# A change to a kernel

A Trainium2 kernel in Tile for eight cores. Each change is traced through the code before it is run; then its result is given, and at the end why.

## The reference

~~~python
import numpy as np
import jax
import jax.numpy as jnp
def _softmax(x, axis=-1):
    return jax.nn.softmax(x, axis=axis)
def _gelu(x):
    return jax.nn.gelu(x, approximate=True)
def _silu(x):
    return jax.nn.silu(x)
def _sigmoid(x):
    return jax.nn.sigmoid(x)
def _layernorm(x, axis=-1, eps=1e-05):
    m = jnp.mean(x, axis=axis, keepdims=True)
    v = jnp.var(x, axis=axis, keepdims=True)
    return (x - m) / jnp.sqrt(v + eps)
def _scatter_add(tgt, idx, src, axis=0):
    return tgt.at[idx].add(src)
def _segment_sum(src, seg, n):
    return jax.ops.segment_sum(src, seg, n)
kernel_name = 'mk_seq_preln_d1_jaxref_r2_1cf509'
def setup_float32(seed: int=0):
    np.random.seed(seed)
    _w = jnp.asarray
    def _L0_attn_setup():
        import jax, jax.numpy as jnp
        import numpy as np
        key = jax.random.key(0)
        ks = jax.random.split(key, 5)
        B, S, D = (2, 1024, 512)
        scale = 0.02
        return {'x': jax.random.normal(ks[0], (B, S, D), dtype=jnp.float32), 'q_proj_weight': jax.random.normal(ks[1], (D, D), dtype=jnp.float32) * scale, 'k_proj_weight': jax.random.normal(ks[2], (D, D), dtype=jnp.float32) * scale, 'v_proj_weight': jax.random.normal(ks[3], (D, D), dtype=jnp.float32) * scale, 'o_proj_weight': jax.random.normal(ks[4], (D, D), dtype=jnp.float32) * scale}
    _L0_attn_in = _L0_attn_setup()
    def _L0_ffn_setup():
        import jax, jax.numpy as jnp
        import numpy as np
        FP8_MAX = 448.0
        def quant_fp8(x):
            amax = jnp.max(jnp.abs(x)).astype(jnp.float32)
            scale = jnp.minimum(FP8_MAX / jnp.maximum(amax, 1e-12), FP8_MAX)
            x_fp8 = jnp.clip(x * scale, -FP8_MAX, FP8_MAX).astype(jnp.float8_e4m3fn)
            return (x_fp8, 1.0 / scale)
        key = jax.random.key(0)
        k1, k2, k3 = jax.random.split(key, 3)
        B, S, IN, OUT = (4, 4096, 512, 512)
        input = jax.random.normal(k1, (B, S, IN), dtype=jnp.float32)
        bound = 1.0 / np.sqrt(IN)
        weight = jax.random.uniform(k2, (OUT, IN), dtype=jnp.float32, minval=-bound, maxval=bound)
        bias = jax.random.uniform(k3, (OUT,), dtype=jnp.float32, minval=-bound, maxval=bound)
        return {'input': input, 'weight': weight, 'bias': bias}
    _L0_ffn_in = _L0_ffn_setup()
    _d = {'L0_attn_x': _L0_attn_in['x'], 'L0_attn_q_proj_weight': _L0_attn_in['q_proj_weight'], 'L0_attn_k_proj_weight': _L0_attn_in['k_proj_weight'], 'L0_attn_v_proj_weight': _L0_attn_in['v_proj_weight'], 'L0_attn_o_proj_weight': _L0_attn_in['o_proj_weight'], 'L0_ffn_weight': _L0_ffn_in['weight'], 'L0_ffn_bias': _L0_ffn_in['bias']}
    _x0 = _d['L0_attn_x']
    _d['L0_attn_x'] = jax.random.normal(jax.random.fold_in(jax.random.key(0), 1), (8, 1024, 512), dtype=_x0.dtype)
    del _x0
    return _d
def reference_float32(L0_attn_x, L0_attn_q_proj_weight, L0_attn_k_proj_weight, L0_attn_v_proj_weight, L0_attn_o_proj_weight, L0_ffn_weight, L0_ffn_bias):
    def _L0_attn_ref(x, q_proj_weight, k_proj_weight, v_proj_weight, o_proj_weight):
        import jax, jax.numpy as jnp
        import numpy as np
        num_heads = 16
        B, S, d_in = x.shape
        d_k = q_proj_weight.shape[0]
        head_size = d_k // num_heads
        def split_heads(t):
            return t.reshape(B, S, num_heads, head_size).transpose(0, 2, 1, 3)
        q = split_heads(jnp.einsum('bsd,kd->bsk', x, q_proj_weight))
        k = split_heads(jnp.einsum('bsd,kd->bsk', x, k_proj_weight))
        v = split_heads(jnp.einsum('bsd,kd->bsk', x, v_proj_weight))
        scale = jnp.float32(head_size) ** (-0.5)
        scores = jnp.einsum('bhtc,bhkc->bhtk', q, k) * scale
        causal = jnp.tril(jnp.ones((S, S), dtype=bool))
        scores = jnp.where(causal, scores, -jnp.inf)
        attn = jax.nn.softmax(scores, axis=-1)
        out = jnp.einsum('bhtk,bhkc->bhtc', attn, v)
        out = out.transpose(0, 2, 1, 3).reshape(B, S, d_k)
        return jnp.einsum('bsv,dv->bsd', out, o_proj_weight)
    def _L0_ffn_ref(input, weight, bias):
        import jax, jax.numpy as jnp
        import numpy as np
        FP8_MAX = 448.0
        def quant_fp8(x):
            amax = jnp.max(jnp.abs(x)).astype(jnp.float32)
            scale = jnp.minimum(FP8_MAX / jnp.maximum(amax, 1e-12), FP8_MAX)
            x_fp8 = jnp.clip(x * scale, -FP8_MAX, FP8_MAX).astype(jnp.float8_e4m3fn)
            return (x_fp8, 1.0 / scale)
        prev_shape = input.shape
        x2d = input.reshape(-1, weight.shape[1])
        w_fp8, w_scale = quant_fp8(weight)
        x_fp8, x_scale = quant_fp8(x2d)
        acc = jnp.matmul(x_fp8.astype(jnp.float32), w_fp8.astype(jnp.float32).T)
        out2d = (acc * (x_scale * w_scale) + bias).astype(jnp.bfloat16)
        out = out2d.reshape(*prev_shape[:-1], weight.shape[0]).astype(input.dtype)
        return out
    x = L0_attn_x
    x = x + _L0_attn_ref(_layernorm(x, axis=-1), L0_attn_q_proj_weight, L0_attn_k_proj_weight, L0_attn_v_proj_weight, L0_attn_o_proj_weight)
    x = x + _L0_ffn_ref(_layernorm(x, axis=-1), L0_ffn_weight, L0_ffn_bias)
    return x
_drawn_inputs = setup_float32
def setup_float32(seed=0):
    import zlib
    import numpy as np
    out = dict(_drawn_inputs(seed))
    spreads = {}
    factors = {'L0_attn_q_proj_weight': 8.0,
     'L0_attn_k_proj_weight': 8.0,
     'L0_attn_v_proj_weight': 2.849,
     'L0_attn_o_proj_weight': 2.816,
     'L0_ffn_bias': 4.124}
    for name, (base, spread) in spreads.items():
        noise = np.random.default_rng([zlib.crc32(name.encode()), seed]).standard_normal(out[name].shape)
        drawn = base * np.exp(spread * noise) if base else spread * noise
        out[name] = jnp.asarray(drawn.astype(out[name].dtype))
    for name, factor in factors.items():
        out[name] = (out[name] * factor).astype(out[name].dtype)
    return out
def setup_inputs():
    return {k: jnp.asarray(v).astype(jnp.bfloat16) for k, v in setup_float32(0).items()}
def reference(**inputs):
    out = reference_float32(**{k: v.astype(jnp.float32) for k, v in inputs.items()})
    return jax.tree.map(lambda v: v.astype(jnp.bfloat16), out)
~~~

## The kernel

This version passes the check below. Parts that the changes do not touch are left out, as marked.

~~~python
import functools
from contextlib import ExitStack
import ml_dtypes
import numpy as np
import concourse.bass as bass
from concourse import mybir
from concourse.libnrt import (
    PhysicalAddress,
    get_dma_mask_from_physical,
    logical_to_physical_core_id,
)
F32 = mybir.dt.float32
# ... lines 13 to 17 left out
AX = mybir.AxisListType
# ... lines 19 to 22 left out
SCALE = float(HD) ** -0.5
OFFSET = 65.0 / SCALE
# ... lines 25 to 38 left out
def kernel(tc, ins, outs):
    nc = tc.nc
    with tc.tile_pool(name="flag", bufs=1) as fpool:
# ... lines 42 to 46 left out
def _layer(tc, ins, outs, redo, exact):
# ... lines 48 to 59 left out
    with (
        tc.tile_pool(name="const" + tag, bufs=1) as const,
        tc.tile_pool(name="big" + tag, bufs=1) as big,
        tc.tile_pool(name="work" + tag, bufs=3) as work,
        tc.tile_pool(name="ptile" + tag, bufs=12) as ptile,
        tc.tile_pool(name="ps" + tag, bufs=5, space=bass.MemoryType.PSUM) as ps,
        tc.tile_pool(name="pbg" + tag, bufs=2, space=bass.MemoryType.PSUM) as pbg,
        tc.tile_pool(name="pav" + tag, bufs=1, space=bass.MemoryType.PSUM) as pav,
        ExitStack() as early_stack,
    ):
        early = early_stack.enter_context(tc.tile_pool(name="early" + tag, bufs=1))
        def inline(arr, name):
            d = nc.inline_tensor(arr.astype(ml_dtypes.bfloat16), name=f"{name}_c{tag}")
            t = const.tile([128, 128], BF16, name=name)
# ... lines 74 to 77 left out
        triT, triT_d = inline(np.where(low.T, 0.0, -1e30), "triT")
        identf_d = nc.inline_tensor(np.eye(128, dtype=np.float32), name=f"identf_c{tag}")
        identf = const.tile([128, 128], F32, name="identf")
        biasb = const.tile([128, 512], BF16, name="biasb")
        xs = early.tile([128, 8, 512], BF16, name="xs")
        x_r = x_d[0].rearrange("(t p) d -> p t d", p=128)
        wn = {nm: early.tile([128, 4, 512], BF16, name=f"wn_{nm}") for nm in "qkvof"}
        def load_w(nm):
            nc.sync.dma_start(out=wn[nm][:], in_=w_d[nm].rearrange("(c p) d -> p c d", p=128))
        for t in range(4):
            nc.sync.dma_start(out=xs[:, t], in_=x_r[:, t])
        nc.sync.dma_start(out=ident[:], in_=ident_d[:])
        load_w("q")
        load_w("k")
        nc.sync.dma_start(out=tri[:], in_=tri_d[:])
        nc.sync.dma_start(out=triT[:], in_=triT_d[:])
        load_w("v")
        nc.sync.dma_start(out=xs[:, 4:8], in_=x_r[:, 4:8])
        load_w("o")
        load_w("f")
        nc.sync.dma_start(out=identf[:], in_=identf_d[:])
        nc.sync.dma_start(out=biasb[:], in_=b_d[:].partition_broadcast(128))
        junk = const.tile([128, 512], BF16, name="junk")
        nc.gpsimd.memset(junk[:], 0.0)
        heads = const.tile([128, 4, 128], BF16, name="heads")
        nc.gpsimd.memset(heads[:], 0.0)
        for j in range(4):
            nc.gpsimd.memset(heads[32 * j : 32 * j + 32, j], 1.0)
        ones = const.tile([128, 128], BF16, name="ones")
        nc.vector.memset(ones[:], 1.0)
        onesf = const.tile([1, 128], F32, name="onesf")
        nc.vector.memset(onesf[:], 1.0)
        eps = const.tile([128, 1], F32, name="eps")
        nc.vector.memset(eps[:], 1e-5)
        nc.scalar.preload_act_table_set("natural_log_exp_and_others")
        xnT = early.tile([128, 4, 1024], BF16, name="xnT")
        wT = {nm: (big if nm == "f" else early).tile([128, 4, 512], BF16, name=f"wT_{nm}") for nm in "qkvof"}
        qT = early.tile([128, 4, 1024], BF16, name="qT")
        kT = early.tile([128, 4, 1024], BF16, name="kT")
        va = early.tile([128, 8, HEADS, 34], BF16, name="va")
        nc.vector.memset(va[:, :, :, 32:33], 1.0)
        x2 = big.tile([128, 8, 512], F32, name="x2")
        hT = big.tile([128, 4, 1024], BF16, name="hT")
        amax = const.tile([128, 13], F32, name="amax")
        nc.vector.memset(amax[:, 8:13], 1e-12)
        nmq = [const.tile([128, 4, 4, 32], BF16, name=f"nmq{i}") for i in range(2)]
        for i in range(2):
            nc.vector.memset(nmq[i][:], 0.0)
        flip = [0]
        def copy(out_ap, in_ap, eng=None):
            if eng is None:
                flip[0] ^= 1
                eng = "v" if flip[0] else "s"
            if eng == "v":
                nc.vector.tensor_copy(out=out_ap, in_=in_ap)
            else:
                nc.scalar.copy(out=out_ap, in_=in_ap)
        starting = [True]
        def bg_f32(name):
            if starting[0]:
                return ps.tile([128, 512], F32, name="s", tag="s")
            return pbg.tile([128, 512], F32, name=name, tag="bg")
        def bg_b16(name):
            if starting[0]:
                return ps.tile([128, 8, 128], BF16, name="s16", tag="s")
            return pbg.tile([128, 8, 128], BF16, name=name, tag="bg")
        def stats(src):
            st = work.tile([128, 6], F32, name="st", bufs=6)
# ... lines 146 to 156 stand in the diff
                dc, kc = 2 * half + j // 4, j % 4
# ... lines 158 to 168 stand in the diff
            )
        def xn_t(t, eng):
            p = bg_b16("px")
            for dc in range(4):
                nc.tensor.transpose(p[:, dc], xns[t][:, dc * 128 : (dc + 1) * 128], ident[:])
            copy(xnT[:, :, t * 128 : (t + 1) * 128], p[:, 0:4], eng)
        def proj_qk(nm, g, c, eng):
            p = bg_f32("pqk")
            for dc in range(4):
                nc.tensor.matmul(
                    p[:],
                    wT[nm][:, dc, g * 128 : (g + 1) * 128],
                    xnT[:, dc, c * 512 : (c + 1) * 512],
                    start=dc == 0,
                    stop=dc == 3,
                )
            copy((qT if nm == "q" else kT)[:, g, c * 512 : (c + 1) * 512], p[:], eng)
        def proj_v(t, eng):
            p = bg_f32("pv")
            for dc in range(4):
                nc.tensor.matmul(
                    p[:], xnT[:, dc, t * 128 : (t + 1) * 128], wT["v"][:, dc], start=dc == 0, stop=dc == 3
                )
            copy(va[:, t, :, 0:32], p[:].rearrange("p (h e) -> p h e", h=HEADS), eng)
        negs = {}
        NS = 64
        kd = [early.tile([128, 4, 128], BF16, name=f"kd{g}") for g in range(4)]
        def proj_k_first(g):
            p = bg_f32("pqk")
            for dc in range(4):
                nc.tensor.matmul(
                    p[:], wT["k"][:, dc, g * 128 : (g + 1) * 128], xnT[:, dc, 0:512], start=dc == 0, stop=dc == 3
                )
            nc.vector.tensor_tensor(
# ... lines 203 to 235 stand in the diff
            p3 = p[:].rearrange("p (h k) -> p h k", h=4)
            nc.tensor.matmul(p3, qT[:, g, 0:128], kd[g][:], start=True, stop=False)
            nc.tensor.matmul(
                p3, ident[:], tri[:].unsqueeze(1).to_broadcast([128, 4, 128]), start=False, stop=True
            )
# ... lines 241 to 249 stand in the diff
                for j in range(4):
                    r = 32 * j
                    for ch in range(nch):
                        w = 512 if ch < half else (qb + 1) * 128
                        p = bg_f32("pe")
                        nc.tensor.matmul(
                            p[:, 0:w],
                            qT[r : r + 32, g, q0 : q0 + 128],
                            kT[r : r + 32, g, ch * 512 : ch * 512 + w],
                            start=True,
                            stop=ch < half,
                            skip_group_check=True,
                        )
                        if ch == half:
                            nc.tensor.matmul(
                                p[:, w - 128 : w], ident[:], tri[:], start=False, stop=True, skip_group_check=True
                            )
                        nc.vector.tensor_reduce(out=mx[:, j, ch : ch + 1], in_=p[:, 0:w], axis=AX.X, op=ALU.max)
                m1 = work.tile([128, 4], F32, name="mxe1")
                nc.vector.tensor_reduce(out=m1[:], in_=mx[:, :, 0:nch], axis=AX.X, op=ALU.max)
                nc.vector.tensor_scalar(out=nm[:, qb, :, 0], in0=m1[:], scalar1=-1.0, scalar2=None, op0=ALU.mult)
        standin_max = exact_max if exact else sampled_max
        standin_first = (lambda g: None) if exact else first_max
        def standin_t(g, c, eng):
            nm = nmq[g % 2]
            pt = bg_b16("ptn")
            for qb in range(4):
                nc.tensor.transpose(pt[:, qb], nm[:, qb].rearrange("p h e -> p (h e)"), ident[:])
            negT = work.tile([128, 512], BF16, name="negT")
            copy(negT[:], pt[:, 0:4].rearrange("p a b -> p (a b)"), eng)
            negs[(g, c)] = negT
        last_mm = [None]
        avs = {}
        attn_cs = {}
        rinv = const.tile([128, 4, 4, 8], F32, name="rinv")
        def scores(g, c, kp):
            negT = negs[(g, c // 2)]
            n0 = (c % 2) * 256
            diag = kp == c
            w = 384 if diag else 512
            sp = [ps.tile([128, 512], F32, name="s", tag="s") for j in range(4)]
            for i in range(2):
                lo = 128 if diag and i else 0
                for j in range(4):
                    r = 32 * j
                    nc.tensor.matmul(
                        sp[j][:, 256 * i : 256 * (i + 1) - lo],
                        kT[r : r + 32, g, (2 * kp + i) * 128 : (2 * kp + i + 1) * 128],
                        qT[r : r + 32, g, c * 256 + lo : (c + 1) * 256],
                        start=i == 0,
                        stop=False,
                        skip_group_check=True,
                    )
            if diag:
                for i in range(2):
                    for j in range(4):
                        r = 32 * j
                        nc.tensor.matmul(
                            sp[j][:, 256 * i : 256 + 128 * i],
                            ones[r : r + 32, :],
                            negT[r : r + 32, n0 + 128 * i : n0 + 256],
                            start=False,
                            stop=False,
                            skip_group_check=True,
                        )
                for j in range(4):
                    last = nc.tensor.matmul(
                        sp[j][:].rearrange("p (a b) -> p a b", a=2)[:, :, 0:128],
# ... lines 318 to 321 left out
                        skip_group_check=True,
                    )
            else:
                for j in range(4):
                    r = 32 * j
                    last = nc.tensor.matmul(
                        sp[j][:].rearrange("p (a b) -> p a b", a=2),
                        ones[r : r + 32, :],
                        negT[r : r + 32, n0 : n0 + 256].unsqueeze(1).to_broadcast([32, 2, 256]),
                        start=False,
                        stop=True,
                        skip_group_check=True,
                    )
            last_mm[0] = last.ins
            pts = []
            for j in range(4):
                pt = ptile.tile([128, 512], BF16, name="pt")
                nc.scalar.activation(pt[:, 0:w], sp[j][:, 0:w], ACTF.Exp, scale=SCALE)
                pts.append(pt)
            return pts
        def av(g, c, kp, pts):
            diag = kp == c
            if kp == 0:
                avs[(g, c)] = pav.tile([128, 2, 4, 33], F32, name="av")
            acc = avs[(g, c)]
            for j in range(4):
                for i in range(2):
                    for qb in range(2):
                        if diag and i and not qb:
                            continue
                        o = 256 if diag and i else 256 * i + 128 * qb
                        nc.tensor.matmul(
                            acc[:, qb, j],
                            pts[j][:, o : o + 128],
                            va[:, 2 * kp + i, 4 * g + j, 0:33],
                            start=kp == 0 and j == 0 and i == 0 and qb == 0,
                            stop=diag and j == 3 and i == 1,
                            skip_group_check=True,
                        )
            if not diag:
                return
            rl = rinv[:, c, g].rearrange("p (b h) -> p b h", b=2)
            nc.vector.reciprocal(out=rl, in_=acc[:, :, :, 32])
            b0 = 2 * (c % 2)
            nc.vector.tensor_tensor(
                out=attn_cs[c // 2][:, b0 : b0 + 2, g * 128 : (g + 1) * 128].rearrange("p b (h e) -> p b h e", h=4),
                in0=acc[:, :, :, 0:32],
                in1=rl.unsqueeze(3).to_broadcast([128, 2, 4, 32]),
                op=ALU.mult,
            )
        aTs = {}
        pos = {}
        def post_t(c, qb, eng, dcs=range(4)):
            t = 4 * c + qb
            if t not in aTs:
                aTs[t] = work.tile([128, 4, 128], BF16, name="aT")
            p = bg_b16("pat")
            for i, dc in enumerate(dcs):
                nc.tensor.transpose(p[:, i], attn_cs[c][:, qb, dc * 128 : (dc + 1) * 128], ident[:])
            copy(aTs[t][:, dcs[0] : dcs[-1] + 1], p[:, 0 : len(dcs)], eng)
        def post_o(c, qb, dcs=range(4)):
            t = 4 * c + qb
            if t not in pos:
                pos[t] = ps.tile([128, 512], F32, name="s", tag="s") if t >= 6 else bg_f32("po")
            if t >= 6 and 0 in dcs:
                nc.tensor.matmul(pos[t][:], ident[:], xs[:, t], start=True, stop=False)
            for dc in dcs:
                nc.tensor.matmul(pos[t][:], aTs[t][:, dc], wT["o"][:, dc], start=dc == 0 and t < 6, stop=dc == 3)
        def post_x(c, qb):
            t = 4 * c + qb
# ... lines 392 to 403 stand in the diff
                nc.vector.scalar_tensor_tensor(
                    out=nb[:], in0=mv[:, 0:1], scalar=-1.0, in1=rs[:], op0=ALU.mult, op1=ALU.mult
                )
                nc.scalar.activation(h32[:], pos[t][:], ACTF.Identity, bias=nb[:], scale=rs[:])
            else:
                nc.vector.tensor_scalar(
                    out=h32[:], in0=x2[:, t], scalar1=mv[:, 0:1], scalar2=rs[:], op0=ALU.subtract, op1=ALU.mult
                )
            h16 = work.tile([128, 512], BF16, name="h16")
            h16s[t] = h16
            nc.gpsimd.tensor_copy(out=h16[:], in_=h32[:])
            nc.vector.tensor_reduce(
                out=amax[:, t : t + 1], in_=h32[:], axis=AX.X, op=ALU.max, apply_absolute_value=True
            )
            if not last:
                nc.gpsimd.tensor_tensor(out=x2[:, t], in0=x2[:, t], in1=biasb[:], op=ALU.add)
        def post_c(c, qb, eng):
            t = 4 * c + qb
            ph = bg_b16("ph")
            for dc in range(4):
                nc.tensor.transpose(ph[:, dc], h16s[t][:, dc * 128 : (dc + 1) * 128], ident[:])
            copy(hT[:, :, t * 128 : (t + 1) * 128], ph[:, 0:4], eng)
        def part_max(dst, col):
            p = bg_f32("pm")
            nc.tensor.transpose(p[0:1, 0:128], col, identf[:])
            nc.vector.tensor_reduce(out=dst, in_=p[0:1, 0:128], axis=AX.X, op=ALU.max)
        def quant_scale(sc, am):
            a = work.tile([1, 1], F32, name="qa")
            nc.vector.tensor_scalar(out=a[:], in0=am, scalar1=1e-12, scalar2=None, op0=ALU.max)
            nc.vector.reciprocal(out=a[:], in_=a[:])
            nc.vector.tensor_scalar(out=sc[:, 0:1], in0=a[:], scalar1=448.0, scalar2=448.0, op0=ALU.mult, op1=ALU.min)
            nc.vector.reciprocal(out=sc[:, 1:2], in_=sc[:, 0:1])
        def bcast(sc, name):
            p = bg_f32("pb")
            nc.tensor.matmul(p[:, 0:2], onesf[:], sc, start=True, stop=True)
            dst = const.tile([128, 2], F32, name=name)
            nc.vector.tensor_copy(out=dst[:], in_=p[:, 0:2])
            return dst
        def grid_step(dst, y, m, step):
            if step == 0:
                nc.vector.tensor_scalar(
                    out=m.bitcast(U16), in0=y.bitcast(U16), scalar1=0x7F80, scalar2=None, op0=ALU.bitwise_and
                )
            elif step == 1:
                nc.vector.tensor_scalar(out=m, in0=m, scalar1=2.0**-6, scalar2=24.0, op0=ALU.max, op1=ALU.mult)
            elif step == 2:
                nc.vector.tensor_tensor(out=y, in0=y, in1=m, op=ALU.add)
            else:
                nc.vector.tensor_tensor(out=dst, in0=y, in1=m, op=ALU.subtract)
        def round_grid(dst, y, m):
            for step in range(4):
                grid_step(dst, y, m, step)
        def warm(n):
            p = bg_f32("pw")
# ... lines 458 to 472 stand in the diff
        warm(1)
        xn_t(2, "s")
# ... lines 475 to 488 stand in the diff
        standin_t(0, 0, "v")
        starting[0] = False
        wsc1 = const.tile([1, 2], F32, name="wsc1")
        wq = early.tile([128, 4, 512], BF16, name="wq")
        wsc = []
        am4 = const.tile([128, 4], F32, name="am4")
        def ffn_w_part(kc):
# ... lines 496 to 504 stand in the diff
        def ffn_w_scale():
            wsc.append(bcast(wsc1[:], "wsc"))
        wy = early.tile([128, 4, 512], BF16, name="wy")
        wm = early.tile([128, 4, 512], BF16, name="wm")
        def ffn_w_op(half, step):
            h = slice(2 * half, 2 * half + 2)
            y, m = wy[:, h], wm[:, h]
            if step == 0:
                nc.vector.tensor_scalar(
                    out=y, in0=wn["f"][:, h], scalar1=wsc[0][:, 0:1], scalar2=448.0, op0=ALU.mult, op1=ALU.min
                )
            elif step == 1:
                nc.vector.tensor_scalar(out=y, in0=y, scalar1=-448.0, scalar2=None, op0=ALU.max)
            else:
                grid_step(wq[:, h], y, m, step - 2)
        P = functools.partial
# ... lines 521 to 571 stand in the diff
        prev = None
        for i, (g, c, kp) in enumerate(batches):
            if c // 2 not in attn_cs:
                attn_cs[c // 2] = work.tile([128, 4, 512], BF16, name="attn_c", bufs=2)
            cur = scores(g, c, kp)
            if prev is not None:
                av(*batches[i - 1], prev)
            with tc.issue_after(last_mm[0]):
# ... lines 580 to 601 stand in the diff
            for k, (lo, hi) in enumerate(((0, 120), (120, 128))):
                nc.vector.tensor_reduce(out=ext[:, i, k : k + 1], in_=rall[:, lo:hi], axis=AX.X, op=op)
        for i, (op, lim) in enumerate(((ALU.is_gt, LIMIT), (ALU.is_lt, 1.0 / LIMIT))):
            nc.vector.tensor_scalar(
                out=amax[:, 9 + 2 * i : 11 + 2 * i],
                in0=ext[:, i],
                scalar1=lim,
                scalar2=1e30,
# ... lines 610 to 615 stand in the diff
        part_max(mine[:], am1[:])
        every = const.tile([1, 8, 1], F32, name="every")
        for qb in (2, 3):
# ... lines 619 to 624 stand in the diff
            )
            cc.wait_inc(cc.sems[0], inc, acquire=[every[:]])
        pg = bg_f32("pg")
        nc.tensor.matmul(pg[:, 0:8], onesf[:], every[:].rearrange("p r f -> p (r f)"), start=True, stop=True)
        warm(6)
        xsc = const.tile([128, 2], F32, name="xsc")
        gam = const.tile([128, 1], F32, name="gam")
        nc.vector.tensor_reduce(out=gam[:], in_=pg[:, 0:8], axis=AX.X, op=ALU.max)
        nc.vector.reciprocal(out=gam[:], in_=gam[:])
        nc.vector.tensor_scalar(
            out=xsc[:, 0:1], in0=gam[:], scalar1=448.0, scalar2=448.0, op0=ALU.mult, op1=ALU.min
        )
        order.enter_context(tc.manual_schedule(engines={mybir.EngineType.DVE}))
        yo = big.tile([128, 8, 512], BF16, name="yo")
        pfs = {}
        def ffn_q(t):
            qx = work.tile([128, 4, 128], BF16, name="qx")
            src = hT[:, :, t * 128 : (t + 1) * 128]
            y = work.tile([128, 4, 128], BF16, name="fy")
            m = work.tile([128, 4, 128], BF16, name="fm")
            if t == 0:
                nc.vector.tensor_scalar(
                    out=y[:], in0=src, scalar1=xsc[:, 0:1], scalar2=448.0, op0=ALU.mult, op1=ALU.min
                )
                nc.vector.tensor_scalar(out=y[:], in0=y[:], scalar1=-448.0, scalar2=None, op0=ALU.max)
            else:
                ys = work.tile([128, 4, 128], BF16, name="fys")
                nc.scalar.activation(ys[:], src, ACTF.Copy, scale=xsc[:, 0:1])
                nc.vector.tensor_scalar(
                    out=y[:], in0=ys[:], scalar1=448.0, scalar2=-448.0, op0=ALU.min, op1=ALU.max
                )
            round_grid(qx[:], y[:], m[:])
            pfs[t] = bg_f32("pf")
            for dc in range(4):
                nc.tensor.matmul(pfs[t][:], qx[:, dc], wT["f"][:, dc], start=dc == 0, stop=dc == 3)
        def ffn_y(t):
            nc.vector.scalar_tensor_tensor(
                out=yo[:, t], in0=pfs[t][:], scalar=xsc[:, 1:2], in1=x2[:, t], op0=ALU.mult, op1=ALU.add
            )
        ffn_q(0)
        nc.vector.reciprocal(out=xsc[:, 1:2], in_=xsc[:, 0:1])
        nc.vector.tensor_tensor(out=xsc[:, 1:2], in0=xsc[:, 1:2], in1=wsc[0][:, 1:2], op=ALU.mult)
        ffn_y(0)
        for t in range(1, 8):
            ffn_q(t)
            if t > 1:
                ffn_y(t - 1)
        ffn_y(7)
        nc.vector.tensor_scalar(
            out=redo[:], in0=gam[0:1, :], scalar1=1e-4, scalar2=0.0, op0=ALU.is_ge, op1=ALU.is_equal
        )
        order.close()
        early_stack.close()
        late = early_stack.enter_context(tc.tile_pool(name="late" + tag, bufs=1))
        NP = 8
        TP = 8 // NP
        gat = [late.tile([128, 7, TP * 512], BF16, name=f"gat{i}") for i in range(NP)]
        o_r = out.rearrange("b (t p) d -> p b t d", p=128)
        with tc.collective(replica_groups=GROUPS, shared_outs=[g_[:] for g_ in gat], sems=NP, stream="gather" + tag if exact else None) as cc:
            for arm in tc.SwitchCoreId([mybir.EngineType.Pool, mybir.EngineType.SP], n=4 * NODE):
                rank, root, mask = _route(arm.node_id_4 & 1, arm.pa.phys)
                if rank == 0:
                    arrivals = _arrivals(arm.node_id_4 & 1, arm.pa.phys)
                    cc.wait_entry_barrier(synchronizes=[])
                    for i in range(NP):
                        nc.sync.dma_start(
                            out=o_r[:, 0, i * TP : (i + 1) * TP], in_=yo[:, i * TP : (i + 1) * TP]
                        )
# ... lines 693 to 708 left out
~~~

## The check

Each version is built for the chip and then run in the instruction-level simulator with its race detector on. The run must end, and the outputs must be finite and agree with the reference within bounds. A version can fail by a data race, a semaphore race, a deadlock, NaN or inf, wrong values, a read of memory that it has not written, or a refusal by the build. The simulator fills memory that was never written with NaN and refuses most reads of bytes that still belong to an earlier tile. Tile gives a tile its slot at its first write; tiles of one tag take their slots in the order in which the code first writes them, while other ready work may be reordered; a deadlock over slots is found when the kernel is built.

## Change 1, to the kernel above

~~~diff
--- before.py
+++ after.py
@@ -146,11 +146,13 @@
             nc.vector.bn_stats(out=st[:], in_=src)
             mv = work.tile([128, 2], F32, name="mv", bufs=6)
             nc.vector.bn_aggr(out=mv[:], in_=st[:])
+            return mv
+        def rstd(mv):
             ln = work.tile([128, 1], F32, name="ln", bufs=6)
             nc.scalar.activation(ln[:], mv[:, 1:2], ACTF.Ln, bias=eps[:])
             rs = work.tile([128, 1], F32, name="rs", bufs=6)
             nc.scalar.activation(rs[:], ln[:], ACTF.Exp, scale=-0.5)
-            return mv, rs
+            return rs
         def transpose_w(nm, src, half, eng):
             p = bg_b16("pw")
             for j in range(8):
@@ -158,11 +160,14 @@
                 nc.tensor.transpose(p[:, j], src[:, kc, dc * 128 : (dc + 1) * 128], ident[:])
             copy(wT[nm][:, 2 * half : 2 * half + 2].rearrange("p a (c k) -> p (a c) k", c=4), p[:], eng)
         xn_st = {}
+        xn_rs = {}
         def xn_s(t):
             xn_st[t] = stats(xs[:, t])
+        def xn_l(t):
+            xn_rs[t] = rstd(xn_st[t])
         xns = {}
         def xn_a(t):
-            mv, rs = xn_st[t]
+            mv, rs = xn_st[t], xn_rs[t]
             xns[t] = work.tile([128, 512], BF16, name="xn")
             nc.vector.tensor_scalar(
                 out=xns[t][:], in0=xs[:, t], scalar1=mv[:, 0:1], scalar2=rs[:], op0=ALU.subtract, op1=ALU.mult
@@ -203,33 +208,32 @@
                 out=kd[g][:], in0=p[:, 0:128].unsqueeze(1).to_broadcast([128, 4, 128]), in1=heads[:], op=ALU.mult
             )
             copy(kT[:, g, 0:512], p[:], "s")
-        def sampled_max(g, c):
+        def sampled_max(g, c, half):
             nm = nmq[g % 2]
-            for half in range(2):
-                p = bg_f32("pst")
-                for i in range(2):
-                    q0 = c * 512 + (2 * half + i) * 128
-                    nc.tensor.matmul(
-                        p[:, 4 * i * NS : 4 * (i + 1) * NS],
-                        qT[:, g, q0 : q0 + 128],
-                        kd[g][:, :, 0:NS],
-                        start=i == 0,
-                        stop=i == 1,
-                        skip_group_check=True,
-                    )
-                mx = work.tile([128, 2, 4], F32, name="mx")
-                nc.vector.tensor_reduce(
-                    out=mx[:], in_=p[:].rearrange("p (b h k) -> p b h k", h=4, b=2), axis=AX.X, op=ALU.max
-                )
-                lo = 1 if c == 0 and half == 0 else 0
-                nc.vector.tensor_scalar(
-                    out=nm[:, 2 * half + lo : 2 * half + 2, :, 0],
-                    in0=mx[:, lo:2],
-                    scalar1=-1.0,
-                    scalar2=-OFFSET,
-                    op0=ALU.mult,
-                    op1=ALU.add,
-                )
+            p = bg_f32("pst")
+            for i in range(2):
+                q0 = c * 512 + (2 * half + i) * 128
+                nc.tensor.matmul(
+                    p[:, 4 * i * NS : 4 * (i + 1) * NS],
+                    qT[:, g, q0 : q0 + 128],
+                    kd[g][:, :, 0:NS],
+                    start=i == 0,
+                    stop=i == 1,
+                    skip_group_check=True,
+                )
+            mx = work.tile([128, 2, 4], F32, name="mx")
+            nc.vector.tensor_reduce(
+                out=mx[:], in_=p[:].rearrange("p (b h k) -> p b h k", h=4, b=2), axis=AX.X, op=ALU.max
+            )
+            lo = 1 if c == 0 and half == 0 else 0
+            nc.vector.tensor_scalar(
+                out=nm[:, 2 * half + lo : 2 * half + 2, :, 0],
+                in0=mx[:, lo:2],
+                scalar1=-1.0,
+                scalar2=-OFFSET,
+                op0=ALU.mult,
+                op1=ALU.add,
+            )
         def first_max(g):
             nm = nmq[g % 2]
             p = bg_f32("pst")
@@ -241,9 +245,9 @@
             mx = work.tile([128, 4], F32, name="mx0")
             nc.vector.tensor_reduce(out=mx[:], in_=p3, axis=AX.X, op=ALU.max)
             nc.vector.tensor_scalar(out=nm[:, 0, :, 0], in0=mx[:], scalar1=-1.0, scalar2=None, op0=ALU.mult)
-        def exact_max(g, half):
+        def exact_max(g, half, part):
             nm = nmq[g % 2]
-            for qb in range(4):
+            for qb in (2 * part, 2 * part + 1):
                 q0 = half * 512 + qb * 128
                 mx = work.tile([128, 4, 2], F32, name="mxe")
                 nch = half + 1
@@ -392,12 +396,16 @@
             nc.vector.tensor_tensor(out=x2[:, t], in0=pos[t][:], in1=xs[:, t], op=ALU.add)
         h16s = {}
         x2_st = {}
+        x2_rs = {}
         def post_s(c, qb, last=False):
             t = 4 * c + qb
             x2_st[t] = stats(pos[t][:] if last else x2[:, t])
+        def post_l(c, qb):
+            t = 4 * c + qb
+            x2_rs[t] = rstd(x2_st[t])
         def post_b(c, qb, last=False):
             t = 4 * c + qb
-            mv, rs = x2_st[t]
+            mv, rs = x2_st[t], x2_rs[t]
             h32 = work.tile([128, 512], F32, name="h32")
             if last:
                 nb = work.tile([128, 1], F32, name="nb")
@@ -458,15 +466,17 @@
             for _ in range(n):
                 nc.tensor.matmul(p[:], junk[:, 0:128], junk[:], start=True, stop=True, skip_group_check=True)
         order = ExitStack()
-        order.enter_context(tc.manual_schedule(engines={mybir.EngineType.PE, mybir.EngineType.DVE}))
+        in_order = {mybir.EngineType.PE, mybir.EngineType.DVE, mybir.EngineType.Activation}
+        order.enter_context(tc.manual_schedule(engines=in_order))
         warm(8)
-        xn_s(0)
-        xn_s(1)
-        xn_s(2)
+        for t in range(3):
+            xn_s(t)
+            xn_l(t)
         xn_a(0)
         xn_t(0, "s")
         warm(1)
         xn_s(3)
+        xn_l(3)
         xn_a(1)
         xn_a(2)
         xn_t(1, "v")
@@ -475,14 +485,15 @@
         warm(1)
         xn_a(3)
         xn_t(3, "v")
-        for half in range(2):
-            transpose_w("q", wn["q"], half, "vs"[half])
-        for half in range(2):
-            transpose_w("k", wn["k"], half, "v")
+        transpose_w("q", wn["q"], 0, "v")
+        transpose_w("q", wn["q"], 1, "s")
+        transpose_w("k", wn["k"], 0, "v")
+        transpose_w("k", wn["k"], 1, "v")
         proj_qk("q", 0, 0, "s")
         proj_k_first(0)
         standin_first(0)
-        standin_max(0, 0)
+        for half in range(2):
+            standin_max(0, 0, half)
         transpose_w("v", wn["v"], 0, "s")
         transpose_w("v", wn["v"], 1, "s")
         proj_qk("q", 1, 0, "s")
@@ -496,9 +507,10 @@
             nc.vector.tensor_reduce(
                 out=am4[:, kc : kc + 1], in_=wn["f"][:, kc], axis=AX.X, op=ALU.max, apply_absolute_value=True
             )
+        am = const.tile([128, 1], F32, name="am")
         def ffn_w_amax():
-            am = work.tile([128, 1], F32, name="am")
             nc.vector.tensor_reduce(out=am[:], in_=am4[:], axis=AX.X, op=ALU.max)
+        def ffn_w_recip():
             wam = work.tile([1, 1], F32, name="wam")
             part_max(wam[:], am[:])
             quant_scale(wsc1, wam[:])
@@ -521,51 +533,53 @@
         bg = {}
         def put(b, *fns):
             bg.setdefault(b, []).extend(fns)
-        def st_max(g, c):
-            return P(standin_max, g, c)
+        def H(g, c, half):
+            return P(standin_max, g, c, half)
+        def QK(nm, g, c, eng):
+            return P(proj_qk, nm, g, c, eng)
         put(0, P(proj_k_first, 1), P(proj_v, 0, "s"), P(proj_v, 1, "s"), P(xn_s, 4))
-        put(1, P(standin_first, 1), st_max(1, 0), P(proj_v, 2, "s"), P(proj_qk, "q", 2, 0, "s"), P(xn_s, 5))
-        put(2, P(standin_t, 1, 0, "v"), P(proj_v, 3, "s"), P(xn_a, 4), P(xn_a, 5))
-        put(3, P(proj_k_first, 2), P(xn_t, 4, "v"), P(xn_s, 6), P(xn_s, 7))
-        put(4, P(standin_first, 2), st_max(2, 0), P(xn_t, 5, "v"))
-        put(5, P(standin_t, 2, 0, "v"), P(proj_qk, "q", 3, 0, "s"), P(xn_a, 6), P(xn_a, 7))
-        put(6, P(proj_k_first, 3), P(xn_t, 6, "v"))
-        put(7, P(standin_first, 3), st_max(3, 0), P(xn_t, 7, "v"), P(ffn_w_part, 0))
-        put(8, P(standin_t, 3, 0, "v"), P(proj_qk, "q", 0, 1, "s"))
-        put(9, P(proj_qk, "k", 0, 1, "s"), P(ffn_w_part, 1))
-        put(10, st_max(0, 1), P(transpose_w, "o", wn["o"], 0, "v"))
-        put(11, P(standin_t, 0, 1, "v"), P(transpose_w, "o", wn["o"], 1, "v"), P(ffn_w_part, 2))
-        put(12, P(proj_v, 4, "v"), P(ffn_w_part, 3))
-        put(13, P(proj_v, 5, "v"), ffn_w_amax)
-        put(14, P(proj_qk, "q", 1, 1, "v"))
-        put(15, P(proj_qk, "k", 1, 1, "v"), ffn_w_scale)
-        put(16, st_max(1, 1))
-        put(17, P(proj_v, 6, "v"))
-        put(18, P(standin_t, 1, 1, "v"), P(proj_v, 7, "v"))
+        put(1, P(standin_first, 1), P(xn_l, 4), P(proj_v, 2, "s"), H(1, 0, 0), QK("q", 2, 0, "s"), H(1, 0, 1))
+        put(1, P(xn_s, 5))
+        put(2, P(proj_v, 3, "s"), P(xn_l, 5), P(standin_t, 1, 0, "v"), P(xn_a, 4))
+        put(3, P(proj_k_first, 2), P(xn_t, 4, "v"), P(xn_a, 5), P(xn_s, 6))
+        put(4, P(standin_first, 2), P(xn_l, 6), QK("q", 3, 0, "s"), H(2, 0, 0), P(xn_t, 5, "v"), H(2, 0, 1))
+        put(4, P(xn_s, 7))
+        put(5, P(proj_k_first, 3), P(xn_l, 7), P(standin_t, 2, 0, "v"), P(xn_a, 6))
+        put(6, P(standin_first, 3), P(xn_t, 6, "v"), H(3, 0, 0), P(xn_a, 7))
+        put(7, H(3, 0, 1), P(xn_t, 7, "v"), QK("q", 0, 1, "s"), P(ffn_w_part, 0))
+        put(8, P(standin_t, 3, 0, "v"), QK("k", 0, 1, "s"), P(ffn_w_part, 1))
+        put(9, H(0, 1, 0), P(transpose_w, "o", wn["o"], 0, "s"), H(0, 1, 1), P(ffn_w_part, 2))
+        put(10, P(transpose_w, "o", wn["o"], 1, "v"), P(proj_v, 4, "s"), P(ffn_w_part, 3))
+        put(11, P(standin_t, 0, 1, "v"), P(proj_v, 5, "v"), ffn_w_amax)
+        put(12, ffn_w_recip, P(proj_v, 6, "v"))
+        put(13, P(proj_v, 7, "v"))
+        put(14, QK("q", 1, 1, "v"), ffn_w_scale)
+        put(15, QK("k", 1, 1, "v"))
+        put(16, H(1, 1, 0), P(post_t, 0, 0, "v"), H(1, 1, 1))
+        put(17, P(post_o, 0, 0), P(post_x, 0, 0), P(post_s, 0, 0))
+        put(18, P(standin_t, 1, 1, "v"), P(post_l, 0, 0), P(post_t, 0, 1, "v"))
+        put(19, P(post_o, 0, 1), P(post_x, 0, 1), P(post_b, 0, 0), P(post_s, 0, 1))
+        put(20, QK("q", 2, 1, "v"), P(post_l, 0, 1))
+        put(21, QK("k", 2, 1, "v"), P(post_b, 0, 1))
+        put(22, H(2, 1, 0), P(post_c, 0, 0, "v"), H(2, 1, 1))
+        put(23, P(post_t, 0, 2, "v"), P(post_c, 0, 1, "v"))
+        put(24, P(standin_t, 2, 1, "v"), P(post_o, 0, 2), P(post_x, 0, 2), P(post_s, 0, 2))
+        put(25, P(transpose_w, "f", wq, 0, "v"), P(post_l, 0, 2))
+        put(26, P(post_b, 0, 2))
+        put(27, QK("q", 3, 1, "v"))
+        put(28, QK("k", 3, 1, "v"))
+        put(29, H(3, 1, 0), P(post_t, 0, 3, "v"), H(3, 1, 1))
+        put(30, P(post_o, 0, 3), P(post_x, 0, 3), P(post_s, 0, 3))
+        put(31, P(standin_t, 3, 1, "v"), P(post_l, 0, 3), P(transpose_w, "f", wq, 1, "v"))
+        put(32, P(post_c, 0, 2, "v"), P(post_b, 0, 3))
+        put(34, P(post_c, 0, 3, "v"))
         for i in range(12):
-            put(17 + i, P(ffn_w_op, i // 6, i % 6))
-        put(19, P(post_t, 0, 0, "v"), P(post_t, 0, 1, "v"))
-        put(20, P(post_o, 0, 0), P(post_x, 0, 0), P(post_s, 0, 0))
-        put(21, P(proj_qk, "q", 2, 1, "v"))
-        put(22, P(proj_qk, "k", 2, 1, "v"), P(post_b, 0, 0))
-        put(23, st_max(2, 1))
-        put(24, P(post_c, 0, 0, "v"), P(post_t, 0, 2, "v"))
-        put(25, P(standin_t, 2, 1, "v"), P(post_o, 0, 1), P(post_x, 0, 1), P(post_s, 0, 1))
-        put(26, P(post_t, 0, 3, "v"))
-        put(27, P(post_b, 0, 1), P(post_o, 0, 2), P(post_x, 0, 2), P(post_s, 0, 2))
-        put(28, P(proj_qk, "q", 3, 1, "v"))
-        put(29, P(proj_qk, "k", 3, 1, "v"), P(post_b, 0, 2))
-        put(30, st_max(3, 1), P(post_c, 0, 1, "v"))
-        put(31, P(transpose_w, "f", wq, 0, "v"), P(post_c, 0, 2, "v"))
-        put(32, P(standin_t, 3, 1, "v"), P(post_o, 0, 3), P(post_x, 0, 3), P(post_s, 0, 3))
-        put(33, P(transpose_w, "f", wq, 1, "v"))
-        put(34, P(post_b, 0, 3))
-        put(36, P(post_t, 1, 0, "v"), P(post_t, 1, 1, "v"), P(post_c, 0, 3, "v"))
-        put(37, P(post_o, 1, 0), P(post_x, 1, 0), P(post_s, 1, 0))
-        put(38, P(post_o, 1, 1), P(post_x, 1, 1), P(post_s, 1, 1), P(post_b, 1, 0))
+            put(15 + i, P(ffn_w_op, i // 6, i % 6))
+        put(37, P(post_t, 1, 0, "v"), P(post_t, 1, 1, "v"))
+        put(38, P(post_o, 1, 0), P(post_x, 1, 0), P(post_s, 1, 0))
         for qb in (2, 3):
             put(39, P(post_t, 1, qb, "v", range(3)))
-        put(39, P(post_b, 1, 1))
+        put(39, P(post_l, 1, 0), P(post_o, 1, 1), P(post_x, 1, 1), P(post_s, 1, 1))
         batches = [
             (g, c, kp) for half in range(2) for g in range(4) for c in (2 * half, 2 * half + 1) for kp in range(c + 1)
         ]
@@ -580,22 +594,20 @@
                 for fn in bg.get(i, []):
                     fn()
             prev = cur
-        for qb in (2, 3):
-            post_o(1, qb, range(3))
+        post_o(1, 2, range(3))
         av(*batches[-1], prev)
+        post_l(1, 1)
+        post_o(1, 3, range(3))
+        post_b(1, 0)
         for qb in (2, 3):
             post_t(1, qb, "vs"[qb % 2], range(3, 4))
+        post_b(1, 1)
         for qb in (2, 3):
             post_o(1, qb, range(3, 4))
         for qb in (2, 3):
             post_s(1, qb, True)
         for qb in (2, 3):
-            post_b(1, qb, True)
-        warm(6)
-        for qb in (0, 1):
-            post_c(1, qb, "s")
-        order.close()
-        order.enter_context(tc.manual_schedule(engines={mybir.EngineType.PE}))
+            post_l(1, qb)
         ext = const.tile([128, 2, 2], F32, name="ext")
         rall = rinv[:].rearrange("p c g e -> p (c g e)")
         for i, op in enumerate((ALU.max, ALU.min)):
@@ -610,6 +622,11 @@
                 op0=op,
                 op1=ALU.mult,
             )
+        for qb in (2, 3):
+            post_b(1, qb, True)
+        warm(6)
+        for qb in (0, 1):
+            post_c(1, qb, "s")
         am1 = work.tile([128, 1], F32, name="am1")
         nc.vector.tensor_reduce(out=am1[:], in_=amax[:], axis=AX.X, op=ALU.max)
         mine = const.tile([1, 1], F32, name="mine")
@@ -619,6 +636,8 @@
             post_c(1, qb, "s")
         for qb in (2, 3):
             nc.vector.tensor_tensor(out=x2[:, 4 + qb], in0=pos[4 + qb][:], in1=biasb[:], op=ALU.add)
+        order.close()
+        order.enter_context(tc.manual_schedule(engines={mybir.EngineType.PE}))
         with tc.collective(replica_groups=GROUPS, shared_outs=[every[:]], sems=1, stream="amax" + tag if exact else None) as cc:
             inc = cc.remote_dma_broadcast_einops(
                 every[:], mine[:], remote_sem=cc.sems[0], repeat="R p f -> S p R f"
~~~

### Trace

1. Hunks in order.
 - `stats` returns only `mv`. The new `rstd(mv)` holds the two Activation instructions (tags `ln`, `rs`, 6 slots each).
 - `xn_l` and `xn_rs` are added, and `xn_a` reads both dicts.
 - `sampled_max` takes `half` and does one half (one bg PSUM tile, tag `mx`). `exact_max` takes `part`, covering `qb` 2·part and 2·part+1.
 - `post_l` and `x2_rs` are added, and `post_b` reads them.
 - The manual schedule now also covers Activation. The prelude is rewritten to call `xn_l` and split stand-ins.
 - `am` moves from `work` to `const`. `ffn_w_amax` is split, and `ffn_w_recip` takes over `part_max` and `quant_scale`.
 - The `bg` table is rewritten. `ffn_w_op` starts at batch 15 (was 17), and `transpose_w("f", ...)` moves to batches 25 and 31 (was 31 and 33).
 - The tail is reordered, and `order.close()` comes later.

2. Batch numbers. `batches` gives 3 per g in the first half (c=0: 1, c=1: 2), so b0-2, 3-5, 6-8, 9-11. The second half has 7 per g (c=2: 3, c=3: 4), so b12-18, 19-25, 26-32, 33-39. In iteration i the order is `scores(i)`, `av(i-1)`, then the `bg[i]` list.

3. Is each `rs` made before its reader?
 - Prelude: `xn_l(0..2)` precede `xn_a(0)`, and `xn_l(3)` precedes `xn_a(3)`.
 - Then `xn_l(4)` b1 and `xn_a(4)` b2; 5 at b2/b3; 6 at b4/b5; 7 at b5/b6.
 - For post: `post_l(0,0)` b18 and `post_b` b19; (0,1) b20/b21; (0,2) b25/b26; (0,3) b31/b32.
 - `post_l(1,0)` is in b39 and its `post_b` follows the loop. `post_l(1,1)` precedes `post_b(1,1)`. The loop of `post_l(1, qb)` precedes `post_b(1, qb, True)`.
 All keys and bytes exist at their reads.

4. Do `mv` slots wrap onto a live tile? The sequence is xn_s 0..7, then post_s 0..7. `mv` number 6 (`xn_s(6)`, b3) needs number 0, whose last reader `xn_a(0)` ran in the prelude. Number 14 (`post_s(1,2)`) needs number 8, last read by `post_b(0,0)` at b19. This closes there, and `ln` and `rs` run the same way.

5. Are stand-ins ready?
 - `scores` for g1, g2, g3 in the first half start at b3, b6, b9; `standin_t` is at b2, b5, b8.
 - In the second half they start at b12, b19, b26, b33; `standin_t` is at b11, b18, b24, b31.
 - `nmq[0]`: H(2,0) b4, t b5, H(0,1) b9, t b11, H(2,1) b22, t b24. `nmq[1]`: b1/b2, b6-7/b8, b16/b18, b29/b31. Each fill is transposed before the next fill.
 - Projections: `QK("q",2,0)` b1 before `standin_first(2)` b4, and `QK("q",3,0)` b4 before `standin_first(3)` b6. `xn_t(7)` stands before `QK("q",0,1)` in b7. The k chunks (b8, 15, 21, 28) precede their H calls, which also serves `exact_max`.

6. Are values ready for `av`? `proj_v` 2 and 3 (b1, b2) precede av of b2 at iteration 3. `proj_v` 4 and 5 (b10, b11) precede av of b14 at 15, and 6 and 7 (b12, b13) precede av of b18 at 19. These are ready.

7. Can the slots lock, now that three engines follow code order?
 - bg has two slots. Each helper consumes its own tile, and `pos[t]` for t<6 is read by the adjacent `post_x`.
 - `aT` has three slots. In b39 the live ones are t=5, 6, 7, and t=4 was last read by `post_o(1,0)` in b38.
 - `h16` has three slots. In the tail t=4, 5, 6, 7 are written before `post_c(1, 0, "s")`. The write for t=7 is `nc.gpsimd.tensor_copy`, outside the three ordered engines, and it waits for the PE transposes of t=4. Those need only the h16 of t=4, and the DVE reduction for t=7 reads `h32`, not `h16`. No cycle appears.

8. `am`: `ffn_w_part` 0..3 run at b7, 8, 9, 10. `ffn_w_amax` at b11 writes `am`, and `ffn_w_recip` at b12 reads it and writes `wsc1`. `ffn_w_scale` at b14 reads `wsc1`, and the first `ffn_w_op` is at b15. In order.

9. Is `wq` complete before its transposes?
 - The writer is `put(15 + i, P(ffn_w_op, i // 6, i % 6))`. In `ffn_w_op`, step ≥ 2 calls `grid_step(wq[:, h], y, m, step - 2)`, and only grid step 3 writes `dst`, so only `ffn_w_op` step 5 writes `wq`.
 - i=5 (half 0, step 5) falls in b20 and writes `wq[:, 0:2]`. A middle trip, i=8 (half 1, step 2), falls in b23 and writes only `wm`. The last, i=11 (half 1, step 5), falls in b26 and writes `wq[:, 2:4]`.
 - The reader is `put(25, P(transpose_w, "f", wq, 0, "v"), ...)`.

10. Does half 0 of `transpose_w` read only half 0 of `wq`? The lines are `dc, kc = 2 * half + j // 4, j % 4` and `nc.tensor.transpose(p[:, j], src[:, kc, dc * 128 : (dc + 1) * 128], ident[:])`. With half=0: j=0 gives kc=0, dc=0; j=2 gives kc=2, dc=0; j=3 gives kc=3; j=7 gives kc=3, dc=1. `half` selects columns, while `kc` runs over all four row blocks. The transposes in b25 therefore read `wq[:, 2]` and `wq[:, 3]`, columns 0:256. In `ffn_w_op`, `half` slices that kc axis: `h = slice(2 * half, 2 * half + 2)`. The two meanings of half differ.

11. Could an ordering rescue it? In b25 the list begins with the transpose; i=10 (half 1, step 4) is appended after it and writes only `y`. The write comes one batch later in code. A dependency can bind a read only to earlier writes, so the b26 write becomes a write after this read. PE is held to code order by `in_order`. No other printed line writes `wq`: it is a plain `early.tile([128, 4, 512], BF16, name="wq")` with no memset. In the earlier table the last write was at b28 and the first transpose at b31.

12. What follows: four of the eight transposes (j=2, 3, 6, 7) take bytes of `wq` that nothing has written. Their products go by `copy` into `wT["f"][:, 0:2]` in the slices for kc=2 and 3. `ffn_q` multiplies by these for every t, so the NaN fill would spread to half of the output columns. The second transpose at b31 follows b26 and is sound.

13. Remaining tail: `post_o(1, 3, range(3))` takes a fifth-or-freed `ps` slot after the exps of b39, which precede it in code. `ext` reads `rinv` after the last `av`. The x2 writes for t=6, 7 follow the `post_b` readers of `pos`. Nothing further is found.

14. Weighing: the b25 read of `wq[:, 2:4]` before its only write in b26 is certain on every schedule that keeps PE in code order. No earlier build fault or cycle was found. The NaN in the output is the consequence of that read, so the forecast is a read of unwritten memory, with NaN as the nearest alternative label.

Verdict before the run: it reads memory that it has not written, or goes out of bounds (chance of passing: 3 in 100).

### Result

The version produced NaN or inf.

~~~text
concourse.bass_interp.WorkerFailure: Worker process crashed during simulation: 1 (exit code 1), 2 (exit code 1), 3 (exit code 1), 4 (exit code 1), 5 (exit code 1), 6 (exit code 1), 7 (exit code 1), 8 (exit code 1)
Worker 1 raised bass_rust.NonfiniteError: pw_1934 has 65536 nan elements, 50%
(The other workers' errors are in this exception's `raised`, and on stderr.)
~~~

## Trying a fix

Steps 9 to 12 found it. `pw_1934` is a `bg_b16("pw")` tile of 128 x 8 x 128 = 131072 elements; 65536 of them, 50%, are j = 2, 3, 6, 7. Half 0's transpose must follow i=11 in batch 26; moving it keeps the new `ffn_w_op` timing.

~~~diff
--- before.py
+++ after.py
@@ -565,7 +565,7 @@
         put(23, P(post_t, 0, 2, "v"), P(post_c, 0, 1, "v"))
         put(24, P(standin_t, 2, 1, "v"), P(post_o, 0, 2), P(post_x, 0, 2), P(post_s, 0, 2))
-        put(25, P(transpose_w, "f", wq, 0, "v"), P(post_l, 0, 2))
+        put(25, P(post_l, 0, 2))
         put(26, P(post_b, 0, 2))
-        put(27, QK("q", 3, 1, "v"))
+        put(27, QK("q", 3, 1, "v"), P(transpose_w, "f", wq, 0, "v"))
         put(28, QK("k", 3, 1, "v"))
         put(29, H(3, 1, 0), P(post_t, 0, 3, "v"), H(3, 1, 1))
~~~

In batch 27 both `wq` halves have been written in code order, by i=5 in batch 20 and i=11 in batch 26, so all eight transposes depend on finished writes; batch 31 already did. `wT["f"]` is first read in `ffn_q`. The moved helper takes one `bg` slot and frees it with its own DVE copy, so the two slots cannot lock. The remaining risk is a fault in the reordered tail that the NaN stopped the run from reaching; none was found by count. Chance of passing: 91 in 100.

The patched version passed the check.

The run confirms that moving half 0's transposes from batch 25 to 27 removes the NaN, and no fault in the reordered tail showed; the patched version was not run on a chip. The patch cures the fault: the reads now follow i = 11 in batch 26. It gives up only the earlier place for that helper. Any later batch before `ffn_q`, such as 28, would order it as well.

## Why change 1 failed

The deciding rule comes from the code: a half of the transpose covers all four row blocks, while a half of the quantisation covers two. A transpose of either half therefore needs both halves of `wq`. Before the change the table wrote last in batch 28 and transposed from batch 31, which protected both.

The chip is harmed too (not run): `wT["f"]` would take leftover SBUF bytes in place of half the weight blocks in its first two `dc` slices, and `ffn_q` multiplies by them.

The trace in hindsight. Steps 9 to 11 decided it, and their counts hold.

Step 14 is false in "the forecast is a read of unwritten memory": the read was not refused as such, and the run stopped on NaN, already in a PSUM tile and before any output. The label that it named as nearest was the one reported.

The patched version keeps the rest of change 1, and its pass settles the slot doubts of steps 4 and 7 for the build, and the order doubts of steps 5 and 7 for the simulator on the paths that were executed. The trace named no second fault. No step rested on left-out lines.

To carry over. When a schedule table moves a producer done in halves against a consumer done in halves, write down which axis each half cuts; here the first half of the transpose needed both halves of `wq`.
